# A change to a kernel

A Trainium2 kernel in raw Bass. Each change is traced through the code before it is run; then its result is given, and at the end why.

## The inputs

The reference program's inputs, by name, type and shape:

~~~text
x: float32 [32, 64, 256]
cond_1024: float32 [32, 256]
L0_cond_Wx: float32 [256, 1024]
L0_cond_Wh: float32 [256, 1024]
L0_cond_b: float32 [1024]
L0_ffn_k0: bool [512, 1024]
L0_ffn_k1: bool [1024, 1024]
L0_ffn_k2: bool [1024, 256]
L0_ffn_s0: float32 []
L0_ffn_s1: float32 []
L0_ffn_s2: float32 []
~~~

## The kernel

This version passes the check below. Lines that stand in the diff are not repeated here, as marked.

~~~python
import concourse.bass as bass
from concourse import mybir
from contextlib import ExitStack
F32 = mybir.dt.float32
F32R = mybir.dt.float32r
F16 = mybir.dt.float16
I32 = mybir.dt.int32
U32 = mybir.dt.uint32
U8 = mybir.dt.uint8
ALU = mybir.AluOpType
ACT = mybir.ActivationFunctionType
AX = mybir.AxisListType
P = 128
B = 32
T = 64
# ... lines 16 to 30 stand in the diff
        self.names = names
        self.counts = {}
    def put(self, fn, waits=(), name=None, step=1):
        if name is not None:
            role = name[0]
            self.counts[role] = self.counts.get(role, 0) + step
            assert name not in self.names, name
            self.names[name] = (role, self.counts[role])
        self.items.append((fn, tuple(waits), name, step))
    def emit(self, eng, sems):
        seen = {}
        for fn, waits, name, step in self.items:
            for w in waits:
                role, value = self.names[w]
                if seen.get(role, 0) < value:
                    seen[role] = value
                    eng.wait_ge(sems[role], value)
            ins = fn(eng)
            if name is not None:
                ins.then_inc(sems[name[0]], step)
def lstm_ffn(nc, xT_d, h0_d, wx_d, wh_d, b_d, k0_d, k1_d, k2_d, s_d, out_d):
    ctx = ExitStack()
    with ctx:
        def sb(name, shape, dt):
            return ctx.enter_context(nc.sbuf_tensor(name, shape, dt))
        def pb(name):
            return ctx.enter_context(nc.psum_tensor(name, [P, 512], F32))
# ... lines 58 to 147 stand in the diff
        dve.put(lambda e: e.tensor_scalar(sc[:, 11:14], sc[:, 8:11], -1.0, None, ALU.mult), [("sg", 1)], ("sg", 2))
        dve.put(lambda e: e.tensor_scalar(sc[:, 5:8], sc[:, 8:11], 2.0, None, ALU.mult), [("sg", 1)], ("sg", 3))
        dve.put(lambda e: e.tensor_tensor(sc[:, 14:16], sv[:, 0:2], sc[:, 5:7], ALU.mult), [("sg", 3)], ("sg", 4))
        dve.put(lambda e: e.tensor_tensor(sc[:, 14:15], sc[:, 14:15], sc[:, 15:16], ALU.mult), [("sg", 4)],
                ("sg", 5))
        dve.put(lambda e: e.scalar_tensor_tensor(sc[:, 15:16], sc[:, 14:15], 2.0 / HS, sv[:, 2:3], ALU.mult,
                                                 ALU.mult), [("sg", 5)], ("sg", 6))
        SG = [sc[:, 8 + i:9 + i] for i in range(2)]
# ... lines 156 to 163 stand in the diff
                     [("dk0", 0), ("sg", 3)], ("w0t", k))
            pool.put(lambda e, o=w0[:, k], k=k: e.tensor_scalar(o, k0[:, k, 0], SG[0], 0.0, ALU.mult, ALU.add),
                     [], ("w0t", 2 + k))
            pool.put(lambda e, o=w0[:, k], t=tmp: e.tensor_tensor(o, o.bitcast(F32), t.bitcast(F32), ALU.add),
                     [("w0t", 2 + k)], ("w0", k))
        for k in range(8):
            load(sp, ("dk1_%d" % (k % 2), k), k1w[:, k % 2], k1_d[:, k], [("w1", k - 2)] if k >= 2 else [])
# ... lines 171 to 177 stand in the diff
            n = len(tiles)
            return [tiles[n - NWK]["free"]] if n >= NWK else []
# ... lines 180 to 207 stand in the diff
                for part in range(2):
                    first, last = k == 0 and part == 0, k == nk - 1 and part == 1
                    if layer == 0:
                        w = w0[:, k, 128 * m:128 * m + 128]
                        x = hq[:, q % 2, part, k].rearrange("p t b -> p (t b)")
                        need = [("hql", 16 * q + 15), ("w0", k)]
                    else:
                        w = w1[:, k, 128 * m:128 * m + 128]
                        x = h1[:, k, part]
                        need = [("lo0", q, k), ("w1", k)]
                    atoms.append((US_PER_MM_F32R, (waits if first else []) + need, lambda w=w, x=x, first=first, last=last, need=need:
                                  pe.put(lambda e: e.matmul(bank[:, :], w, x, start=first, stop=last),
                                         (waits if first else []) + need,
                                         ("L%d" % layer, q, m) if last else None)))
            done = {"kind": "l", "q": q, "layer": layer, "m": m, "bank": bank}
            return atoms, done
        def out_tile(q, k):
            atoms = []
            for mo in range(2):
                for part in range(2):
# ... lines 228 to 234 stand in the diff
                                                            stop=last), need,
                                         ("A", q, mo) if last else
                                         ("O", q, k) if mo == 1 and part == 1 else None)))
            done = {"kind": "o", "q": q} if k == 7 else None
            return atoms, done
        def x_evac(d):
# ... lines 241 to 253 stand in the diff
            q, layer, m = d["q"], d["layer"], d["m"]
            waits = [("L%d" % layer, q, m)]
            if layer == 0 and q > 0:
                waits.append(("L1", q - 1, 7))
            if layer == 1 and m >= NH2:
                waits.append(("O", q, m - NH2))
# ... lines 260 to 283 stand in the diff
            if spec[0] == "l":
                return layer_tile(*spec[1:])
            return out_tile(*spec[1:])
        def chunk_specs(q):
            s = [("l", q, 0, m) for m in range(8)]
            for m in range(8):
                s.append(("l", q, 1, m))
                if m >= 1:
# ... lines 292 to 385 stand in the diff
            dve.put(lambda e: e.tensor_tensor(h32[:, t % 16], oP[:, :, :], tC[:, :, :], ALU.mult),
                    [("hql", t - 16)] if t >= 16 else [], ("h32", t))
            dve.put(lambda e: e.tensor_tensor(h16[:, s, :, 1], h32[:, t % 16], h16[:, s, :, 0], ALU.subtract),
                    [("h32", t)], ("hl", t))
            q, tt = t // 16, t % 16
            waits = [("h32", t)] + ([("L0", q - 2, 7)] if q >= 2 else [])
            pool.put(lambda e: e.tensor_copy(hq[:, q % 2, 0, :, tt], h32[:, tt]), waits, ("hqh", t))
            pool.put(lambda e: e.tensor_tensor(hq[:, q % 2, 1, :, tt], h32[:, tt],
                                               hq[:, q % 2, 0, :, tt].bitcast(F32), ALU.subtract),
                     [("hqh", t)], ("hql", t))
        def cost_of(spec):
            if spec[0] == "x":
                return 8 * US_PER_MM_F32
            if spec[0] == "l":
                return (4 if spec[2] == 0 else 16) * US_PER_MM_F32R
            return 4 * US_PER_MM_F32R
        gen = flow([spec for ph in phases for spec in ph] + chunk_specs(3))
        held = None
        credit = 0.0
        for t in range(T):
            lstm_pe(t)
            credit += sum(cost_of(s_) for s_ in phases[t // 16]) / 16
            ended = []
            while credit > 0.1:
                held = held or next(gen)
                cost, need, go, done = held
                if any(w not in names for w in need):
                    break
                go()
                held = None
# ... lines 416 to 428 stand in the diff
                break
            cost, need, go, done = held
            go()
# ... lines 432 to 438 stand in the diff
        sems = {r: ctx.enter_context(nc.semaphore("s_" + r)) for r in roles}
        block = ctx.enter_context(nc.Block())
        @block.sync
        def _(eng):
            sp.emit(eng, sems)
        @block.scalar
        def _(eng):
            act.emit(eng, sems)
        @block.vector
        def _(eng):
            dve.emit(eng, sems)
        @block.gpsimd
        def _(eng):
            pool.emit(eng, sems)
        @block.tensor
        def _(eng):
            pe.emit(eng, sems)
def kernel(x, cond_1024, L0_cond_Wx, L0_cond_Wh, L0_cond_b, L0_ffn_k0, L0_ffn_k1, L0_ffn_k2, L0_ffn_s0, L0_ffn_s1,
           L0_ffn_s2):
    import numpy as np
    import concourse.bacc as bacc
    from concourse.bass_utils import run_bass_kernel_spmd as run
    def gate_order(w):
        return np.concatenate([w[..., 768:1024], w[..., 0:768]], axis=-1)
    def gate_tiles(w):
        return gate_order(np.asarray(w)).reshape(2, P, NJ, 128).transpose(1, 2, 0, 3)
    def bits(k):
        return np.ascontiguousarray(np.asarray(k)).view(np.uint32)
    x = np.asarray(x)
    a = {
        "xT": x.reshape(B, NC, 4, 2, P).transpose(4, 1, 3, 2, 0).reshape(P, NC, 2, 128),
        "h0": np.asarray(cond_1024).reshape(B, 2, P).transpose(2, 1, 0),
        "wx": gate_tiles(L0_cond_Wx),
        "wh": gate_tiles(L0_cond_Wh),
        "b": gate_order(np.asarray(L0_cond_b)).reshape(NJ, P).T,
        "k0": bits(L0_ffn_k0).reshape(2, 2, P, 256).transpose(2, 1, 0, 3),
        "k1": bits(L0_ffn_k1).reshape(8, P, 256).transpose(1, 0, 2),
        "k2": bits(L0_ffn_k2).reshape(8, P, 64).transpose(1, 0, 2),
        "s": np.broadcast_to(np.stack([np.asarray(L0_ffn_s0), np.asarray(L0_ffn_s1), np.asarray(L0_ffn_s2)]),
                             (P, 3)),
    }
    nc = bacc.Bacc("TRN2", target_bir_lowering=False, num_devices=1)
    arrays, args = {}, []
    for name, v in a.items():
        v = np.ascontiguousarray(v)
        arrays["in_" + name] = v
        args.append(nc.dram_tensor("in_" + name, v.shape, mybir.dt.from_np(v.dtype), kind="ExternalInput").ap())
    args.append(nc.dram_tensor("out_y", (NQ, 2, P, 512), F32, kind="ExternalOutput").ap())
    lstm_ffn(nc, *args)
    r = run(nc, [arrays], core_ids=[0])
    got = r.results[0]["out_y"]
    return np.ascontiguousarray(got.reshape(NQ, 2, P, 16, B).transpose(4, 0, 3, 1, 2).reshape(B, T, 256))
~~~

## The check

Each version is built for the chip and then run in the instruction-level simulator with its race detector on. The run must end, and the outputs must be finite and agree with the reference within bounds. A version can fail by a data race, a semaphore race, a deadlock, NaN or inf, wrong values, a read of memory that it has not written, or a refusal by the build. The simulator fills memory that was never written with NaN and refuses most reads of bytes that still belong to an earlier tile.

## Change 1, to the kernel above

~~~diff
--- before.py
+++ after.py
@@ -16,15 +16,13 @@
 NJ = 8
 NC = T // 4
 NQ = 4
-RING = 8
-NWK = 4
-NH2 = 4
+RING = 12
+NWK = 3
+NH2 = 3
 HS = 1024.0
 US_PER_MM_F32 = 0.222
 US_PER_MM_F32R = 0.216
-HEAD_BUDGET = 2.3
-S_CAP = 3
-M_CAP = 1
+HEAD_BUDGET = 2.6
 class Engine:
     def __init__(self, names):
         self.items = []
@@ -58,90 +56,62 @@
         xT = sb("xT", [P, NC, 2, 128], F32)
         h0 = sb("h0", [P, 2, 128], F32)
         wx = sb("wx", [P, NJ, 2, 128], F32)
-        wh = sb("wh", [P, NJ, 2, 128], F32)
         w16 = sb("w16", [P, 2, NJ, 2, 128], F16)
         bias = sb("bias", [P, NJ], F32)
-        bias2 = sb("bias2", [P, 2], F32)
         sv = sb("sv", [P, 3], F32)
         sc = sb("sc", [P, 16], F32)
+        sc2 = sb("sc2", [P, 2], F32)
         sci = sb("sci", [P, 8], I32)
         w0 = sb("w0", [P, 2, 1024], F32R)
         w1 = sb("w1", [P, 8, 1024], F32R)
         w2 = sb("w2", [P, 8, 256], F32R)
         h1 = sb("h1", [P, 8, 2, 512], F32R)
         h2 = sb("h2", [P, NH2, 2, 512], F32R)
-        k0w = sb("k0", [P, 2, 2, 256], U32)
-        k1w = sb("k1", [P, 2, 256], U32)
-        k2w = sb("k2", [P, 8, 64], U32)
         xw = sb("xw", [P, RING, NJ, 128], F32)
+        wh = xw[:, 10:12].rearrange("p s (j k) c -> p (s j) k c", k=2)
         hq = sb("hq", [P, 2, 2, 2, 16, B], F32R)
         h32 = sb("h32", [P, 16, 2, B], F32)
         h16 = sb("h16", [P, 2, 2, 2, B], F16)
-        aA = sb("aA", [P, 6, B], F32)
-        aB = sb("aB", [P, 2, B], F32)
-        sA = sb("sA", [P, 6, B], F32)
-        sB = sb("sB", [P, 2, B], F32)
-        tA = sb("tA", [P, 6 * B], F32)
-        tB = sb("tB", [P, 2 * B], F32)
+        sT = sb("sT", [P, NJ, B], F32)
+        aT = sb("aT", [P, NJ, B], F32)
+        tT = sb("tT", [P, NJ * B], F32)
+        rT = sb("rT", [P, 2, 512], F32)
+        biasS = sb("biasS", [P, NJ], F32)
+        warm = sb("warm", [P, NJ], F32)
         oP = sb("oP", [P, 2, B], F32)
         vT = sb("vT", [P, 2 * B], F32)
         uT = sb("uT", [P, 2 * B], F32)
         cD = sb("cD", [P, 2 * B], F32)
         tC = sb("tC", [P, 2, B], F32)
         y = sb("y", [P, 2, 512], F32)
-        G = [pb("G0"), pb("G1")]
+        G = [pb("G0"), pb("G1"), pb("G2")]
         ACC = [pb("ACC0"), pb("ACC1")]
         WK = [pb(f"WK{i}") for i in range(NWK)]
-        k0 = k0w[:, :, :, :].bitcast(U8)
-        k1 = k1w[:, :, :].bitcast(U8)
-        k2 = k2w[:, :, :].bitcast(U8)
+        k0w = xw[:, 9].rearrange("p (k h a) c -> p k h (a c)", k=2, h=2).bitcast(U32)
+        k1w = xw[:, 8, 0:4].rearrange("p (k a) c -> p k (a c)", k=2).bitcast(U32)
+        k2w = xw[:, 8, 4:8].rearrange("p j c -> p (j c)").bitcast(U32)
+        k0 = k0w.bitcast(U8)
+        k1 = k1w.bitcast(U8)
+        k2 = k2w.bitcast(U8)
         names = {}
         pe, act, dve, pool, sp = (Engine(names) for _ in range(5))
         def load(queue, name, dst, src, waits=()):
             queue.put(lambda e, d=dst, s=src: e.dma_start(d, s), waits, name, 16)
         load(sp, ("dx0", 0), xT[:, 0], xT_d[:, 0])
+        load(act, ("db", 0), bias[:, :], b_d[:, :])
         for g in range(4):
             load(sp if g % 2 == 0 else act, ("dwx%d" % g, 0), wx[:, 2 * g:2 * g + 2], wx_d[:, 2 * g:2 * g + 2])
-        load(act, ("db", 0), bias[:, :], b_d[:, :])
+        load(act, ("ds", 0), sv[:, :], s_d[:, :])
         load(act, ("dh0", 0), h0[:, :, 0:B], h0_d)
         load(act, ("dwh0", 0), wh[:, 0:4], wh_d[:, 0:4])
         load(sp, ("dwh1", 0), wh[:, 4:8], wh_d[:, 4:8])
         load(sp, ("dx1", 0), xT[:, 1:4], xT_d[:, 1:4])
-        load(sp, ("ds", 0), sv[:, :], s_d[:, :])
-        load(sp, ("dk0", 0), k0w[:, :, :, :], k0_d)
+        load(sp, ("dk0", 0), k0w, k0_d)
         load(sp, ("dx2", 0), xT[:, 4:NC], xT_d[:, 4:NC])
-        load(sp, ("dk2", 0), k2w[:, :, :], k2_d)
+        load(sp, ("dk2", 0), k2w, k2_d)
         def x_ready(c):
             return ("dx0", 0) if c == 0 else ("dx1", 0) if c < 4 else ("dx2", 0)
         pool.put(lambda e: e.memset(h0[:, :, B:128], 0.0), (), ("h0z", 0))
-        dve.put(lambda e: e.tensor_reduce(sc[:, 0:1], wh[:, 0:4].rearrange("p a b c -> p (a b c)"), op=ALU.max,
-                                          axis=AX.X, apply_absolute_value=True), [("dwh0", 0)], ("mx", 0))
-        dve.put(lambda e: e.tensor_reduce(sc[:, 1:2], wh[:, 4:8].rearrange("p a b c -> p (a b c)"), op=ALU.max,
-                                          axis=AX.X, apply_absolute_value=True), [("dwh1", 0)], ("mx", 1))
-        dve.put(lambda e: e.tensor_tensor(sc[:, 2:3], sc[:, 0:1], sc[:, 1:2], ALU.max), [("mx", 1)], ("mx", 2))
-        pool.put(lambda e: e.partition_all_reduce(sc[:, 3:4], sc[:, 2:3], P, bass.bass_isa.ReduceOp.max),
-                 [("mx", 2)], ("amx", 0))
-        dve.put(lambda e: e.tensor_scalar(sci[:, 0:1], sc[:, 3:4].bitcast(I32), 0x7F800000, None, ALU.bitwise_and),
-                [("amx", 0)], ("sc", 0))
-        dve.put(lambda e: e.tensor_scalar(sci[:, 1:2], sci[:, 0:1], float(60 << 23), None, ALU.max),
-                [("sc", 0)], ("sc", 1))
-        dve.put(lambda e: e.tensor_scalar(sci[:, 2:3], sci[:, 1:2], -1.0, float(267 << 23), ALU.mult, ALU.add),
-                [("sc", 1)], ("sc", 2))
-        dve.put(lambda e: e.tensor_scalar(sci[:, 3:4], sci[:, 1:2], float(-(23 << 23)), None, ALU.add),
-                [("sc", 1)], ("sc", 3))
-        scale = sci[:, 2:3].bitcast(F32)
-        unscale = sci[:, 3:4].bitcast(F32)
-        dve.put(lambda e: e.tensor_scalar(sc[:, 4:5], scale, 2.0, None, ALU.mult), [("sc", 2)], ("sc", 4))
-        scale2 = sc[:, 4:5]
-        flat = "p a b c -> p (a b c)"
-        for i, (a, b, s) in enumerate(((0, 2, scale2), (2, 8, scale))):
-            src = wh[:, a:b].rearrange(flat)
-            hi = w16[:, 0, a:b].rearrange(flat)
-            lo = w16[:, 1, a:b].rearrange(flat)
-            act.put(lambda e, o=hi, s_=src, k=s: e.activation(o, s_, ACT.Copy, scale=k),
-                    [("sc", 4), ("dwh0", 0), ("dwh1", 0)], ("whi", i))
-            dve.put(lambda e, o=lo, s_=src, k=s, h=hi: e.scalar_tensor_tensor(o, s_, k, h, ALU.mult, ALU.subtract),
-                    [("whi", i)], ("wlo", i))
         dve.put(lambda e: e.tensor_scalar(sc[:, 5:8], sv[:, 0:3], 0.0, 2.0, ALU.is_ge, ALU.mult),
                 [("ds", 0)], ("sg", 0))
         dve.put(lambda e: e.tensor_scalar(sc[:, 8:11], sc[:, 5:8], -1.0, None, ALU.add), [("sg", 0)], ("sg", 1))
@@ -156,8 +126,55 @@
         NSG = [sc[:, 11 + i:12 + i] for i in range(2)]
         SG2 = [sc[:, 5 + i:6 + i] for i in range(2)]
         FAC = sc[:, 15:16]
-        dve.put(lambda e: e.tensor_scalar(bias2[:, :], bias[:, 0:2], 2.0, None, ALU.mult), [("db", 0)],
-                ("b2", 0))
+        act.put(lambda e: e.activation(warm[:, :], bias[:, :], ACT.Tanh), [("db", 0)])
+        dve.put(lambda e: e.tensor_reduce(sc[:, 0:1], wh[:, 0:4].rearrange("p a b c -> p (a b c)"), op=ALU.max,
+                                          axis=AX.X, apply_absolute_value=True), [("dwh0", 0)], ("mx", 0))
+        dve.put(lambda e: e.tensor_reduce(sc[:, 1:2], wh[:, 4:8].rearrange("p a b c -> p (a b c)"), op=ALU.max,
+                                          axis=AX.X, apply_absolute_value=True), [("dwh1", 0)], ("mx", 1))
+        dve.put(lambda e: e.tensor_tensor(sc[:, 2:3], sc[:, 0:1], sc[:, 1:2], ALU.max), [("mx", 1)], ("mx", 2))
+        pool.put(lambda e: e.partition_all_reduce(sc[:, 3:4], sc[:, 2:3], P, bass.bass_isa.ReduceOp.max),
+                 [("mx", 2)], ("amx", 0))
+        dve.put(lambda e: e.tensor_scalar(sci[:, 0:1], sc[:, 3:4].bitcast(I32), 0x7F800000, None, ALU.bitwise_and),
+                [("amx", 0)], ("sc", 0))
+        dve.put(lambda e: e.tensor_scalar(sci[:, 1:2], sci[:, 0:1], float(60 << 23), None, ALU.max),
+                [("sc", 0)], ("sc", 1))
+        for n, (mul, add) in enumerate(((-1.0, 267 << 23), (-1.0, 277 << 23), (1.0, -(24 << 23)))):
+            dve.put(lambda e, n=n, mul=mul, add=add: e.tensor_scalar(sci[:, 2 + n:3 + n], sci[:, 1:2], mul,
+                                                                     float(add), ALU.mult, ALU.add),
+                    [("sc", 1)], ("sc", 2 + n))
+        dve.put(lambda e: e.tensor_scalar(sc2[:, :], sci[:, 2:4].bitcast(F32), 2.0, None, ALU.mult), [("sc", 3)],
+                ("sc", 5))
+        scale, scale2 = sci[:, 2:3].bitcast(F32), sc2[:, 0:1]
+        gain, gain2 = sci[:, 3:4].bitcast(F32), sc2[:, 1:2]
+        flat = "p a b c -> p (a b c)"
+        for i in range(4):
+            src = wh[:, 2 * i:2 * i + 2].rearrange(flat)
+            hi = w16[:, 0, 2 * i:2 * i + 2].rearrange(flat)
+            s = scale2 if i == 0 else scale
+            if i < 2:
+                act.put(lambda e, o=hi, s_=src, k=s: e.activation(o, s_, ACT.Copy, scale=k),
+                        [("sc", 5), ("dwh0", 0), ("dwh1", 0)], ("whiA", i))
+            else:
+                pool.put(lambda e, o=hi, s_=src, k=s: e.tensor_scalar(o, s_, k, 0.0, ALU.mult, ALU.add),
+                         [("sc", 5), ("dwh1", 0)], ("whiP", i))
+        def w_lo(i):
+            src = wh[:, 2 * i:2 * i + 2].rearrange(flat)
+            hi = w16[:, 0, 2 * i:2 * i + 2].rearrange(flat)
+            lo = w16[:, 1, 2 * i:2 * i + 2].rearrange(flat)
+            s = scale2 if i == 0 else scale
+            dve.put(lambda e, o=lo, s_=src, k=s, h=hi: e.scalar_tensor_tensor(o, s_, k, h, ALU.mult, ALU.subtract),
+                    [("whiA" if i < 2 else "whiP", i)], ("wlo", i))
+        dve.put(lambda e: e.tensor_scalar(biasS[:, 0:2], bias[:, 0:2], gain2, None, ALU.mult), [("sc", 5)], None)
+        dve.put(lambda e: e.tensor_scalar(biasS[:, 2:8], bias[:, 2:8], gain, None, ALU.mult), [("db", 0)],
+                ("bs", 0))
+        w_lo(0)
+        w_lo(2)
+        w_lo(1)
+        w_lo(3)
+        def load_half(e):
+            half_gain.append(e.alloc_register("half_gain"))
+            return e.reg_load(half_gain[0], sci[0:1, 4:5])
+        half_gain = []
         for k in range(2):
             tmp = h1[:, k].rearrange("p a c -> p (a c)")
             pool.put(lambda e, o=tmp, k=k: e.tensor_scalar(o, k0[:, k, 1], NSG[0], 0.0, ALU.mult, ALU.add),
@@ -171,7 +188,7 @@
             pool.put(lambda e, k=k: e.tensor_scalar(w1[:, k], k1[:, k % 2], SG2[1], NSG[1], ALU.mult, ALU.add),
                      [("dk1_%d" % (k % 2), k)], ("w1", k))
         pool.put(lambda e: e.tensor_scalar(w2[:, :, :].rearrange("p a b -> p (a b)"),
-                                           k2[:, :, :].rearrange("p a b -> p (a b)"), 2.0, -1.0, ALU.mult,
+                                           k2, 2.0, -1.0, ALU.mult,
                                            ALU.add), [("dk2", 0)], ("w2", 0))
         tiles = []
         def bank_free():
@@ -180,28 +197,32 @@
         def x_tile(c, half):
             bank = WK[len(tiles) % NWK]
             waits = bank_free()
-            tiles.append({"free": ("xev", c, half)})
+            tiles.append({"free": ("xev%d" % half, c)})
             atoms = []
+            def mm(mi, w, m, need, first, last, name):
+                out = bank[:, 128 * mi:128 * mi + 128]
+                atoms.append((US_PER_MM_F32, need,
+                              lambda: pe.put(lambda e: e.matmul(out, w, m, start=first, stop=last,
+                                                                skip_group_check=c == 0), need, name)))
             for mi in range(4):
                 j = 4 * half + mi
-                out = bank[:, 128 * mi:128 * mi + 128]
-                ops = [(wx[:, j, k], xT[:, c, k], [x_ready(c), ("dwx%d" % (j // 2), 0)]) for k in range(2)]
-                if c == 0:
-                    ops += [(wh[:, j, k], h0[:, k], [("dwh%d" % (j // 4), 0), ("dh0", 0), ("h0z", 0)])
-                            for k in range(2)]
-                for n, (w, m, need) in enumerate(ops):
-                    last = mi == 3 and n == len(ops) - 1
-                    atoms.append((US_PER_MM_F32, (waits if n == 0 and mi == 0 else []) + need, lambda w=w, m=m, n=n, last=last, out=out, need=need, mi=mi, L=len(ops):
-                                  pe.put(lambda e: e.matmul(out, w, m, start=n == 0, stop=n == L - 1),
-                                         (waits if n == 0 and mi == 0 else []) + need,
-                                         ("X", c, half) if last else None)))
+                for k in range(2):
+                    end = k == 1 and c > 0
+                    mm(mi, wx[:, j, k], xT[:, c, k],
+                       (waits if mi == 0 and k == 0 else []) + [x_ready(c), ("dwx%d" % (j // 2), 0)],
+                       k == 0 and (mi == 0 or c > 0), end, ("X", c, half) if end and mi == 3 else None)
+            if c == 0:
+                for mi in range(4):
+                    j = 4 * half + mi
+                    for k in range(2):
+                        mm(mi, wh[:, j, k], h0[:, k], [("dwh%d" % (j // 4), 0), ("dh0", 0), ("h0z", 0)],
+                           False, k == 1 and mi == 3, ("X", 0, half) if k == 1 and mi == 3 else None)
             done = {"kind": "x", "c": c, "half": half, "bank": bank}
             return atoms, done
         def layer_tile(q, layer, m):
             bank = WK[len(tiles) % NWK]
             waits = bank_free()
-            name = ("lo%d" % layer, q, m)
-            tiles.append({"free": name})
+            tiles.append({"free": ("lo%d" % layer, q, m) if q == 3 else ("r", q, layer, m)})
             atoms = []
             nk = 2 if layer == 0 else 8
             for k in range(nk):
@@ -228,7 +249,7 @@
                     last = k == 7 and part == 1
                     need = [("lo1", q, k), ("w2", 0)]
                     if k == 0 and q > 0:
-                        need.append(("y", q - 1, mo))
+                        need.append(("yz", q - 1, mo))
                     atoms.append((US_PER_MM_F32R, need, lambda mo=mo, part=part, last=last, need=need:
                                   pe.put(lambda e: e.matmul(ACC[mo][:, :], w2[:, k, 128 * mo:128 * mo + 128],
                                                             h2[:, k % NH2, part], start=k == 0 and part == 0,
@@ -241,13 +262,22 @@
             c, half, bank = d["c"], d["half"], d["bank"]
             for mi in range(4):
                 j = 4 * half + mi
-                bv = bias2[:, j:j + 1] if j < 2 else bias[:, j:j + 1]
-                waits = [("X", c, half), ("db", 0)] + ([("b2", 0)] if j < 2 else [])
+                waits = [("X", c, half), ("bs", 0)]
                 if c >= RING:
-                    waits.append(("aB", 4 * (c - RING) + 3))
-                act.put(lambda e, mi=mi, j=j, bv=bv: e.activation(
-                    xw[:, c % RING, j], bank[:, 128 * mi:128 * mi + 128], ACT.Identity, bias=bv,
-                    scale=2.0 if j < 2 else 1.0), waits, ("xev", c, half) if mi == 3 else None)
+                    waits.append(("a2", 4 * (c - RING) + 3))
+                elif c >= 10:
+                    waits.append(("wlo", 3))
+                elif c >= 8:
+                    waits.append(("w2", 0))
+                out, src, b_ = xw[:, c % RING, j], bank[:, 128 * mi:128 * mi + 128], biasS[:, j:j + 1]
+                k = gain2 if j < 2 else gain
+                name = ("xev%d" % half, c) if mi == 3 else None
+                if c == 0 and half == 1:
+                    dve.put(lambda e, out=out, src=src, b_=b_, k=k: e.tensor_scalar(out, src, k, b_, ALU.mult,
+                                                                                    ALU.add), waits, name)
+                else:
+                    act.put(lambda e, out=out, src=src, b_=b_, k=k: e.activation(out, src, ACT.Identity, bias=b_,
+                                                                                 scale=k), waits, name)
         def l_dst(d, part):
             return h1[:, d["m"], part] if d["layer"] == 0 else h2[:, d["m"] % NH2, part]
         def l_hi(d):
@@ -260,24 +290,32 @@
             if layer == 1 and q > 0 and m < NH2:
                 waits.append(("O", q - 1, m + 8 - NH2) if m + 8 - NH2 < 7 else ("A", q - 1, 1))
             act.put(lambda e: e.activation(l_dst(d, 0), d["bank"][:, :], ACT.Relu), waits, ("hi%d" % layer, q, m))
-        def l_lo(d, half, halves):
+        def l_lo_dve(d):
+            layer = d["layer"]
+            dve.put(lambda e: e.scalar_tensor_tensor(l_dst(d, 1), d["bank"][:, :], 0.0, l_dst(d, 0).bitcast(F32),
+                                                     ALU.max, ALU.subtract),
+                    [("hi%d" % layer, d["q"], d["m"])], ("lo%d" % layer, d["q"], d["m"]))
+        r_used = []
+        def l_lo_pool(d):
             q, layer, m = d["q"], d["layer"], d["m"]
-            w = 512 // halves
-            cut = slice(half * w, half * w + w)
-            dve.put(lambda e: e.scalar_tensor_tensor(l_dst(d, 1)[:, cut], d["bank"][:, cut], 0.0,
-                                                     l_dst(d, 0)[:, cut].bitcast(F32), ALU.max, ALU.subtract),
-                    [("hi%d" % layer, q, m)], ("lo%d" % layer, q, m) if half == halves - 1 else None)
+            r = rT[:, len(r_used) % 2]
+            act.put(lambda e: e.activation(r, d["bank"][:, :], ACT.Relu), r_used[-2:-1], ("r", q, layer, m))
+            r_used.append(("lo%d" % layer, q, m))
+            pool.put(lambda e: e.tensor_tensor(l_dst(d, 1), r, l_dst(d, 0).bitcast(F32), ALU.subtract),
+                     [("r", q, layer, m)], ("lo%d" % layer, q, m))
         def y_out(q, mo):
             xin = xT[:, 4 * q:4 * q + 4, mo]
-            dve.put(lambda e: e.scalar_tensor_tensor(
-                y[:, mo].rearrange("p (a b) -> p a b", a=4), ACC[mo][:, :].rearrange("p (a b) -> p a b", a=4),
-                FAC, xin, ALU.mult, ALU.add),
-                [("A", q, mo), ("sg", 6), x_ready(4 * q + 3)] + ([("out%d" % mo, q - 1)] if q else []),
-                ("y", q, mo))
+            yv = y[:, mo].rearrange("p (a b) -> p a b", a=4)
+            waits = [("A", q, mo), ("sg", 6)] + ([("out%d" % mo, q - 1)] if q else [])
+            if q < 3:
+                act.put(lambda e: e.activation(y[:, mo], ACC[mo][:, :], ACT.Copy, scale=FAC), waits, ("yz", q, mo))
+                pool.put(lambda e: e.tensor_tensor(yv, yv, xin, ALU.add), [("yz", q, mo), x_ready(4 * q + 3)],
+                         ("y", q, mo))
+            else:
+                dve.put(lambda e: e.scalar_tensor_tensor(
+                    yv, ACC[mo][:, :].rearrange("p (a b) -> p a b", a=4), FAC, xin, ALU.mult, ALU.add),
+                    waits + [x_ready(15)], ("y", q, mo))
             sp.put(lambda e: e.dma_start(out_d[q, mo], y[:, mo]), [("y", q, mo)], ("out%d" % mo, q), 16)
-        work = []
-        for c in range(11):
-            work.append((0, [("x", c, 0), ("x", c, 1)]))
         def run(spec):
             if spec[0] == "x":
                 return x_tile(*spec[1:])
@@ -292,94 +330,95 @@
                     s.append(("o", q, m - 1))
             s.append(("o", q, 7))
             return s
-        phases = [[("x", c, h) for c in range(1, 11) for h in range(2)]]
+        x_specs = [("x", c, h) for c in range(1, NC) for h in range(2)]
+        n_head = 22
+        phases = [x_specs[:n_head]]
+        rest = x_specs[n_head:]
         for q in range(3):
             specs = chunk_specs(q)
-            extra = [("x", c, h) for c in ([11, 12], [13, 14], [15])[q] for h in range(2)]
-            at = [14, 18, 11, 20][:len(extra)]
-            for e_, i in zip(extra, sorted(at)):
-                specs.insert(i, e_)
+            mine = rest[len(rest) * q // 3:len(rest) * (q + 1) // 3]
+            for n, e_ in enumerate(mine):
+                specs.insert(10 + n * 12 // max(1, len(mine)), e_)
             phases.append(specs)
         def flow(specs):
             for spec in specs:
                 atoms, done = run(spec)
                 for n, (cost, need, go) in enumerate(atoms):
                     yield cost, need, go, (done if n == len(atoms) - 1 else None)
-        pend = []
         def start_evac(d):
             if d["kind"] == "x":
                 x_evac(d)
             elif d["kind"] == "l":
                 l_hi(d)
-                pend.append(lambda d=d: l_lo(d, 0, 2))
-                pend.append(lambda d=d: l_lo(d, 1, 2))
+                if d["q"] == 3:
+                    l_lo_dve(d)
+                else:
+                    l_lo_pool(d)
             else:
-                pend.append(lambda d=d: y_out(d["q"], 0))
-                pend.append(lambda d=d: y_out(d["q"], 1))
-        def drain(n):
-            for _ in range(min(n, len(pend))):
-                pend.pop(0)()
-        for half in range(2):
-            atoms, d = x_tile(0, half)
-            for _, _, go in atoms:
-                go()
+                y_out(d["q"], 0)
+                y_out(d["q"], 1)
+        both = [x_tile(0, half) for half in range(2)]
+        for lo, hi in ((0, 8), (8, 16)):
+            for atoms, _ in both:
+                for _, _, go in atoms[lo:hi]:
+                    go()
+        for _, d in both:
             x_evac(d)
+        act.put(load_half, [("sc", 4)])
+        GROUPS = ((0, 4), (4, 6), (6, 8))
         def lstm_pe(t):
             if t == 0:
                 return
             s = (t - 1) % 2
-            for j in range(NJ):
-                g, gj = (G[0], j) if j < 6 else (G[1], j - 6)
-                for n, (part, k) in enumerate(((0, 0), (0, 1), (1, 0), (1, 1))):
-                    need = [("hl", t - 1)] + ([("wlo", 0), ("wlo", 1)] if t == 1 else [])
-                    last = n == 3 and j in (5, 7)
-                    pe.put(lambda e, j=j, part=part, k=k, n=n, g=g, gj=gj: e.matmul(
-                        g[:, 64 * gj:64 * gj + 64], w16[:, part, j, k],
-                        h16[:, s, k].rearrange("p a b -> p (a b)"),
-                        start=n == 0, stop=n == 3),
-                        need, ("G", t, j) if last else None)
-        def gates(j0, j1):
-            g = G[0] if j0 == 0 else G[1]
-            return g[:, :].rearrange("p (j h b) -> p j h b", j=NJ, h=2)[:, 0:j1 - j0]
-        def lstm_add(t):
+            for g, (j0, j1) in enumerate(GROUPS):
+                for j in range(j0, j1):
+                    out = G[g][:, 64 * (j - j0):64 * (j - j0) + 64]
+                    for n, (part, k) in enumerate(((0, 0), (0, 1), (1, 0), (1, 1))):
+                        need = [("hl", t - 1)] + ([("wlo", j // 2)] if t == 1 and part else
+                                                  [("whiA" if j < 4 else "whiP", j // 2)] if t == 1 else [])
+                        pe.put(lambda e, j=j, part=part, k=k, n=n, out=out: e.matmul(
+                            out, w16[:, part, j, k], h16[:, s, k].rearrange("p a b -> p (a b)"),
+                            start=n == 0, stop=n == 3),
+                            need, ("G%d" % g, t) if n == 3 and j == j1 - 1 else None)
+        def lstm_gates(t):
             c, tt = t // 4, t % 4
             xs = xw[:, c % RING].rearrange("p j (t b) -> p j t b", t=4)[:, :, tt]
-            for lab, j0, j1, s_, a_ in (("A", 0, 6, sA, aA), ("B", 6, 8, sB, aB)):
-                v = gates(j0, j1)
-                dve.put(lambda e, v=v, s_=s_, j0=j0, j1=j1: e.scalar_tensor_tensor(
-                    s_[:, :, :], v[:, :, 1], unscale, xs[:, j0:j1], ALU.mult, ALU.add),
-                    [("G", t, j1 - 1), ("xev", c, 0), ("xev", c, 1)], ("s" + lab, t))
-            for lab, j0, j1, s_, a_ in (("A", 0, 6, sA, aA), ("B", 6, 8, sB, aB)):
-                v = gates(j0, j1)
-                dve.put(lambda e, v=v, s_=s_, a_=a_: e.scalar_tensor_tensor(
-                    a_[:, :, :], v[:, :, 0], unscale, s_[:, :, :], ALU.mult, ALU.add),
-                    [("s" + lab, t)], ("a" + lab, t))
+            if t == 0:
+                for g, (j0, j1) in enumerate(GROUPS):
+                    act.put(lambda e, j0=j0, j1=j1: e.activation(
+                        tT[:, B * j0:B * j1].rearrange("p (j b) -> p j b", b=B), xs[:, j0:j1], ACT.Tanh,
+                        scale=half_gain[0]), [("xev0", 0), ("xev1", 0)], ("t%d" % g, t))
+                return
+            def add(g, which):
+                j0, j1 = GROUPS[g]
+                v = G[g][:, 0:64 * (j1 - j0)].rearrange("p (j h b) -> p j h b", h=2, b=B)
+                if which == "s":
+                    dve.put(lambda e: e.tensor_tensor(sT[:, j0:j1], v[:, :, 1], xs[:, j0:j1], ALU.add),
+                            [("G%d" % g, t), ("xev0", c), ("xev1", c)], ("s%d" % g, t))
+                else:
+                    dve.put(lambda e: e.tensor_tensor(aT[:, j0:j1], v[:, :, 0], sT[:, j0:j1], ALU.add),
+                            [("s%d" % g, t)], ("a%d" % g, t))
+            for g, which in ((0, "s"), (1, "s"), (0, "a"), (1, "a"), (2, "s"), (2, "a")):
+                add(g, which)
+            for g, (j0, j1) in enumerate(GROUPS):
+                act.put(lambda e, j0=j0, j1=j1: e.activation(
+                    tT[:, B * j0:B * j1], aT[:, j0:j1].rearrange("p j b -> p (j b)"), ACT.Tanh,
+                    scale=half_gain[0]), [("a%d" % g, t)], ("t%d" % g, t))
         def lstm_rest(t):
-            c = t // 4
-            if t == 0:
-                xs = xw[:, 0].rearrange("p j (t b) -> p j t b", t=4)[:, :, 0]
-                act.put(lambda e: e.activation(tA[:, :].rearrange("p (j b) -> p j b", b=B), xs[:, 0:6], ACT.Tanh,
-                                               scale=0.5), [("xev", 0, 0), ("xev", 0, 1)], ("tA", t))
-                act.put(lambda e: e.activation(tB[:, :].rearrange("p (j b) -> p j b", b=B), xs[:, 6:8], ACT.Tanh,
-                                               scale=0.5), [], ("tB", t))
-            else:
-                act.put(lambda e: e.activation(tA[:, :], aA[:, :, :].rearrange("p j b -> p (j b)"), ACT.Tanh,
-                                               scale=0.5), [("aA", t)], ("tA", t))
-                act.put(lambda e: e.activation(tB[:, :], aB[:, :, :].rearrange("p j b -> p (j b)"), ACT.Tanh,
-                                               scale=0.5), [("aB", t)], ("tB", t))
-            drain(M_CAP)
+            lstm_gates(t)
+            tg, ti, tf, to = (tT[:, 64 * i:64 * i + 64] for i in range(4))
             vout = cD if t == 0 else vT
-            dve.put(lambda e: e.scalar_tensor_tensor(vout[:, :], tA[:, 64:128], 1.0, tA[:, 0:64], ALU.add, ALU.mult),
-                    [("tA", t)], ("D", t) if t == 0 else None)
+            dve.put(lambda e: e.scalar_tensor_tensor(vout[:, :], ti, 1.0, tg, ALU.add, ALU.mult),
+                    [("t0", t)], ("D", t) if t == 0 else None)
             if t > 0:
-                dve.put(lambda e: e.scalar_tensor_tensor(uT[:, :], tA[:, 128:192], 1.0, cD[:, :], ALU.add, ALU.mult),
-                        [("D", t - 1)], ("U", t))
+                dve.put(lambda e: e.scalar_tensor_tensor(uT[:, :], tf, 1.0, cD[:, :], ALU.add, ALU.mult),
+                        [("t1", t), ("D", t - 1)], ("U", t))
                 dve.put(lambda e: e.scalar_tensor_tensor(cD[:, :], uT[:, :], 0.5, vT[:, :], ALU.mult, ALU.add),
                         [("U", t)], ("D", t))
             act.put(lambda e: e.activation(tC[:, :, :].rearrange("p j b -> p (j b)"), cD[:, :], ACT.Tanh, scale=0.5),
                     [("D", t)], ("tC", t))
-            dve.put(lambda e: e.tensor_scalar(oP[:, :, :].rearrange("p j b -> p (j b)"), tB[:, :], HS / 2, HS / 2,
-                                              ALU.mult, ALU.add), [("tB", t)], ("oP", t))
+            dve.put(lambda e: e.tensor_scalar(oP[:, :, :].rearrange("p j b -> p (j b)"), to, HS / 2, HS / 2,
+                                              ALU.mult, ALU.add), [("t2", t)], ("oP", t))
             s = t % 2
             dve.put(lambda e: e.tensor_tensor(h16[:, s, :, 0], oP[:, :, :], tC[:, :, :], ALU.mult),
                     [("tC", t), ("oP", t)], None)
@@ -416,13 +455,9 @@
                 credit -= cost
                 if done:
                     ended.append(done)
-            if t > 0:
-                lstm_add(t)
             lstm_rest(t)
             for d in ended:
                 start_evac(d)
-            drain(S_CAP)
-        drain(len(pend))
         while True:
             held = held or next(gen, None)
             if held is None:
@@ -432,7 +467,6 @@
             held = None
             if done:
                 start_evac(done)
-                drain(len(pend))
         for mo in range(2):
             sp.put(lambda e: e.nop(), [("out%d" % mo, 3)])
         roles = sorted({v[0] for v in names.values()})
~~~

### Trace

1. The hunks, in order.
- Constants: `RING` 8→12, `NWK` 4→3, `NH2` 4→3.
- Buffers: `wh`, `k0w`, `k1w`, `k2w` become views of `xw` slots 10:12, 9, 8, 8. New `rT`, `biasS`, `warm`, `sc2`, `sT`, `aT`, `tT`; PSUM bank `G2`; loads reordered; the scale block removed here.
- Scale block re-added later, with `whiA` (ScalarE), `whiP` (GpSimd), `w_lo`, `biasS`, `load_half`.
- `w2` reads the flat `k2`.
- `x_tile`: role `xev0`/`xev1`, new flags for c = 0. `layer_tile`: free name `r` for q < 3.
- `out_tile`: waits on `yz`.
- `x_evac`: new waits, one VectorE branch.
- `l_lo_dve`, `l_lo_pool`, `y_out` split by q; roles `lo0`, `lo1`, `y`, `r`, `yz`.
- Phases, three gate groups, `lstm_gates`; `pend` and `drain` removed.

2. Space. PSUM: 3 + 2 + 3 = 8 banks, which fits. SBUF per partition: `xw` +16384, `wh` −8192, `h2` −4096, the k buffers −8192, `rT` +4096, small tiles under 100. The net is near zero.

3. Aliases in `xw`. One slot is 8×128 fp32. `k0w` is 2×2×256 words, one slot. `k1w` is 2×256 words, j 0:4 of slot 8; `k2w` is 512 words, j 4:8. `wh` is 2048 words, slots 10 and 11.
- Can evacuation of c = 8, 9 overwrite the keys early? It waits `("w2", 0)`, which GpSimd issues after all `w0t` and `w1` reads; that closes it.
- For c = 10, 11, `("wlo", 3)` is the fourth `wlo` count (order 0, 2, 1, 3). Those four wait on `whiA` and `whiP`, so the VectorE, ScalarE and GpSimd readers are finished. The TensorE reads of `wh` belong to c = 0 and precede `("X", 10, half)`; the Trainium skill, "PSUM — Partial Sum Buffer", states that matmuls complete in program order.
- For c ≥ 12, `("a2", 4*(c-12)+3)`: t = 3 for c = 12, t = 15 for c = 15. `a2` waits `s2`, the last VectorE reader of `xs` in that step.

4. Do the flags of c = 0 accumulate correctly? `start` is `k == 0 and (mi == 0 or c > 0)`, so only the first matmul in the bank clears the bits. Columns of mi = 1..3 find clear bits, overwrite at k = 0, and add afterwards. The `wh` matmuls with `first=False` add onto set bits. The halves use WK0 and WK1, so interleaving `atoms[0:8]` and `atoms[8:16]` mixes no bank. The sum is right.

5. Bank conflict in the c = 0, half 1 evacuation: only VectorE reads WK1, after `("X", 0, 1)`. Role `xev1` gets its first increment from VectorE and later ones from ScalarE. The next half-1 tile, x(1,1), is tile 3, in WK0, freed by `("xev0", 0)`, not by `("xev1", 0)`. Its ScalarE evacuation is issued after the t = 0 gate activations, which wait `("xev1", 0)` on the ScalarE queue. The two increments are therefore ordered.

6. Scales. With E the exponent of the maximum, `scale` is 2^(140−E), `gain` 2^(150−E), the register 2^(E−151). The old `unscale` was 2^(E−150), so `gain` × `unscale` = 1 and the register equals 0.5 × `unscale`. The tanh argument (G + gain·x)·2^(E−151) matches the old one. `load_half` waits `("sc", 4)`, the writer of `sci[:, 4:5]`. `biasS[:, 0:2]` reads `bias` with only `("sc", 5)`; that count descends from `dwh0`, a different DMA than `db`, and the `("db", 0)` wait on VectorE comes one instruction later. Completion of `dwh0` does not state that `db` landed, so this read is a possible race. Whether a register is accepted as `scale` the Trainium skill does not say.

7. `l_lo_pool`, by hand. `r_used[-2:-1]` is empty for calls 0 and 1, and for call n names the `lo` of call n−2, the reader of the same `rT` slot; that reuse is ordered. GpSimd reads `r` and `l_dst(d, 0)` waiting only `r`, which follows `hi` on the FIFO ScalarE queue. GpSimd touches SBUF only. The bank is freed by `r`, its last reader.

8. Roles with two incrementing engines. `lo0` counts 1..24 come from GpSimd (q = 0..2), 25..32 from VectorE (q = 3). Can count 25 be reached early? `hi0(3,0)` waits `("L1", 2, 7)`, whose matmuls need `("lo0", 2, 7)` = 24. Ordered. `lo1`: `lo1(3,0)` waits `hi1(3,0)`, after `("L1", 3, 0)`, which TensorE issues after `o(2,7)`, which waited `("lo1", 2, 7)`. Ordered.

9. Role `y`. Counts 1..6 are GpSimd (`("y", 2, 0)` = 5, `("y", 2, 1)` = 6), and `("y", 3, 0)` = 7 is VectorE. It waits `("A", 3, 0)`, `("sg", 6)`, `("out0", 2)`. `("out0", 2)` follows count 5 only. `A` follows `("yz", 2, 1)`, which precedes the GpSimd add, not its completion. Does another chain cover count 6? Chunk 2 ends near t = 63. If `y_out(2, 1)` is put before the last `hql`, then `L0(3, ·)` waiting `("hql", 63)` covers it through the GpSimd queue. The schedule decides where `o(2,7)` lands.

10. Schedule. The first atom of L0(3,0) needs `("hql", 63)`, unnamed until `lstm_rest(63)`. Phase 3 holds chunk 2 plus x specs, and the credit sums to its full cost at t = 63, with the loop stopping at credit ≤ 0.1, below one atom (0.216). The last atoms of `o(2,7)` need `("lo1", 2, 7)`, which the evacuation of L1(2,7) names at t = 63 at the earliest, so they go in the closing `while True` loop. The order in the step is `lstm_rest(t)`, then `start_evac(d)`, and that loop follows both, so `y_out(2, ·)` is put after `hql(63)`. Lines using `HEAD_BUDGET` are not printed among those shown; no printed line uses it.

11. GpSimd work after `("y", 2, 1)`: q = 3 uses `l_lo_dve` and the VectorE `y_out`, so nothing follows it on GpSimd. Its only waiter is the SP store `("out1", 2)`. `y_out(3, 0)` does not wait `out1`. So the VectorE increment making 7 and the GpSimd increment making 6 are unordered. The SP wait `y ≥ 6` can be met by 5 plus the VectorE increment, a wait that different increments can meet. In time the GpSimd add comes first by far, but no semaphore orders the pair.

12. Remaining places. `o(3,0)` waits `("yz", 2, mo)`, which exists. G banks: the next step's matmuls wait `hl`, after all VectorE adds. `aT` rewrites at t+1 follow `hl(t)`, after `tC` and `oP`, hence after `t0..t2`. `x_ready(15)` is `dx2`. The name check for c ≥ 12 in phase 1 needs `a2` at t = 3, 7, long present.

13. Weighing. The earliest suspect is step 6: the VectorE read of `bias[:, 0:2]` with no path to `("db", 0)`. `db` and `dwh0` share the ScalarE queue, but the Trainium skill, "DMA: Bandwidth & Descriptors", states that completion is not FIFO per issuing engine. Earlier VectorE waits on DMAs or other engines are `ds`, `dwh0`, `dwh1`, `amx` only, and the ScalarE `db` wait in `warm` comes after those DMAs are issued. The missing order holds on every schedule and is met in the prologue, before the `y` semaphore fault at the end. The forecast is a data race on `bias`, with the semaphore race second.

Verdict before the run: it fails with a data race (chance of passing: 30 in 100).

### Result

The version failed with a data race.

~~~text
PsumBankConflict: PSUM bank conflict (core 0): PE WRITE(WK0) and the earlier Activation READ(WK0) both use PSUM bank 5, partitions 0-31, and nothing orders them: the earlier instruction is Activation instruction #29 and engine PE is only synchronized with Activation instructions through #25.
Prior Instruction I-138 : ACT Activation out=[dt.float32@xw_set+1920:[[12288, 128], [1, 128]]] in=[dt.float32@WK0_set+384:[[512, 128], [1, 128]], dt.float32@biasS_set+7:[[8, 128], [1, 1]], dt.float32@sci_set+3:[[8, 128], [1, 1]], 0] func=ActivationFunctionType.Identity  update:S[s_xev1]++1
Current Instruction I-3478 :  PE Matmult out=[dt.float32@WK0_set:[[512, 128], [1, 128]]] in=[dt.float32@xT_set+768:[[4096, 128], [1, 128]], dt.float32@wx_set:[[2048, 128], [1, 128]]] start_tensor_calc=True stop_tensor_calc=False tile_size=(128, 128) tile_position=(0, 0) 
~~~

## Why change 1 failed

Another version passed the same check. Against the failing version (the hunks that bear on the fault; 4 others are left out):

~~~diff
--- before.py
+++ after.py
@@ -24,13 +24,15 @@
 US_PER_MM_F32R = 0.216
 HEAD_BUDGET = 2.6
 class Engine:
-    def __init__(self, names):
+    def __init__(self, names, owner):
+        self.owner = owner
         self.items = []
         self.names = names
         self.counts = {}
     def put(self, fn, waits=(), name=None, step=1):
         if name is not None:
             role = name[0]
+            assert self.owner.setdefault(role, self) is self, role
             self.counts[role] = self.counts.get(role, 0) + step
             assert name not in self.names, name
             self.names[name] = (role, self.counts[role])
@@ -93,8 +95,8 @@
         k0 = k0w.bitcast(U8)
         k1 = k1w.bitcast(U8)
         k2 = k2w.bitcast(U8)
-        names = {}
-        pe, act, dve, pool, sp = (Engine(names) for _ in range(5))
+        names, owner = {}, {}
+        pe, act, dve, pool, sp = (Engine(names, owner) for _ in range(5))
         def load(queue, name, dst, src, waits=()):
             queue.put(lambda e, d=dst, s=src: e.dma_start(d, s), waits, name, 16)
         load(sp, ("dx0", 0), xT[:, 0], xT_d[:, 0])
@@ -191,13 +193,17 @@
                                            k2, 2.0, -1.0, ALU.mult,
                                            ALU.add), [("dk2", 0)], ("w2", 0))
         tiles = []
+        def xev(c, half):
+            return ("xevD", 0) if (c, half) == (0, 1) else ("xev%d" % half, c)
+        def lo_of(layer, q, m):
+            return (("loD%d" if q == 3 else "lo%d") % layer, q, m)
         def bank_free():
             n = len(tiles)
             return [tiles[n - NWK]["free"]] if n >= NWK else []
         def x_tile(c, half):
             bank = WK[len(tiles) % NWK]
             waits = bank_free()
-            tiles.append({"free": ("xev%d" % half, c)})
+            tiles.append({"free": xev(c, half)})
             atoms = []
             def mm(mi, w, m, need, first, last, name):
                 out = bank[:, 128 * mi:128 * mi + 128]
@@ -271,7 +277,7 @@
                     waits.append(("w2", 0))
                 out, src, b_ = xw[:, c % RING, j], bank[:, 128 * mi:128 * mi + 128], biasS[:, j:j + 1]
                 k = gain2 if j < 2 else gain
-                name = ("xev%d" % half, c) if mi == 3 else None
+                name = xev(c, half) if mi == 3 else None
                 if c == 0 and half == 1:
                     dve.put(lambda e, out=out, src=src, b_=b_, k=k: e.tensor_scalar(out, src, k, b_, ALU.mult,
                                                                                     ALU.add), waits, name)
@@ -310,12 +316,12 @@
             if q < 3:
                 act.put(lambda e: e.activation(y[:, mo], ACC[mo][:, :], ACT.Copy, scale=FAC), waits, ("yz", q, mo))
                 pool.put(lambda e: e.tensor_tensor(yv, yv, xin, ALU.add), [("yz", q, mo), x_ready(4 * q + 3)],
-                         ("y", q, mo))
+                         ("yD" if q == 3 else "y", q, mo))
             else:
                 dve.put(lambda e: e.scalar_tensor_tensor(
                     yv, ACC[mo][:, :].rearrange("p (a b) -> p a b", a=4), FAC, xin, ALU.mult, ALU.add),
-                    waits + [x_ready(15)], ("y", q, mo))
-            sp.put(lambda e: e.dma_start(out_d[q, mo], y[:, mo]), [("y", q, mo)], ("out%d" % mo, q), 16)
+                    waits + [x_ready(15)], ("yD" if q == 3 else "y", q, mo))
+            sp.put(lambda e: e.dma_start(out_d[q, mo], y[:, mo]), [("yD" if q == 3 else "y", q, mo)], ("out%d" % mo, q), 16)
         def run(spec):
             if spec[0] == "x":
                 return x_tile(*spec[1:])
@@ -387,14 +393,14 @@
                 for g, (j0, j1) in enumerate(GROUPS):
                     act.put(lambda e, j0=j0, j1=j1: e.activation(
                         tT[:, B * j0:B * j1].rearrange("p (j b) -> p j b", b=B), xs[:, j0:j1], ACT.Tanh,
-                        scale=half_gain[0]), [("xev0", 0), ("xev1", 0)], ("t%d" % g, t))
+                        scale=half_gain[0]), [xev(0, 0), xev(0, 1)], ("t%d" % g, t))
                 return
             def add(g, which):
                 j0, j1 = GROUPS[g]
                 v = G[g][:, 0:64 * (j1 - j0)].rearrange("p (j h b) -> p j h b", h=2, b=B)
                 if which == "s":
                     dve.put(lambda e: e.tensor_tensor(sT[:, j0:j1], v[:, :, 1], xs[:, j0:j1], ALU.add),
-                            [("G%d" % g, t), ("xev0", c), ("xev1", c)], ("s%d" % g, t))
+                            [("G%d" % g, t), xev(c, 0), xev(c, 1)], ("s%d" % g, t))
                 else:
                     dve.put(lambda e: e.tensor_tensor(aT[:, j0:j1], v[:, :, 0], sT[:, j0:j1], ALU.add),
                             [("s%d" % g, t)], ("a%d" % g, t))
~~~

The fault is in the code: `self.counts = {}` belongs to each `Engine`, while `names` and the semaphore are shared per role. A role incremented from two engines therefore gets wrong wait values. In the original kernel only ScalarE incremented `xev`.

After the change, VectorE names `("xev1", 0)` with value 1. ScalarE starts its own count, so `("xev1", 1)` also gets 1, although its increment takes `s_xev1` to 2.

With `NWK = 3`, tiles 0, 3 and 6 share WK0.
- Tile 3 is x(1,1). Its last evacuation is I-138 (`xw_set+1920` = slot 1, j = 7).
- Tile 6 is x(3,0). Its first matmul is I-3478 (`xT_set+768` = 3 × 256), and `bank_free()` gives it `("xev1", 1)`.
- Tile 4 already made TensorE wait for value 1 under `("xev1", 0)`. So `seen.get(role, 0) < value` is false for tile 6, no wait is emitted, and the write is unordered with ScalarE's read.

The repair cures the fault. `xev()` gives the VectorE evacuation its own role `xevD`, so `("xev1", 1)` = 1 is ScalarE's own first increment. The `owner.setdefault` assert refuses any role shared between engines.

A chip would be exposed too. The Trainium skill, "PSUM — Partial Sum Buffer", states that two engines in one bank and quadrant at once raise a collision error and read wrong data.

The trace in hindsight. Wrong cause: a race on `bias` was blamed. Step 5 examined `xev1`, ordered its increments and never computed the values.
- Step 8, "25..32 from VectorE": the values are 1..8, already met by GpSimd's 24. The same holds for `lo1`, so neither "Ordered" protects the q = 3 waits (not run).
- Step 9, "`("y", 3, 0)` = 7": it is 1. The q = 3 stores get no wait, a further fault beside step 11's, which stands because the SP wait for `("y", 2, 1)` is still 6 (neither was run); `yD` removes both.
- Step 13, "met in the prologue": nothing was reported there, and no printed hunk of the passing version touches the line. `dwh0` likely covers `db`: both span 128 partitions on one queue, with strongly ordered increments. The pass settles nothing about the chip.

Step 10 needed no left-out line: the listing and the diff together print the whole kernel, and no line uses `HEAD_BUDGET`. Step 12 misstates the name check: it tests only the `need` lists of the matmuls, not the `a2` waits of `x_evac`, and phase 1 holds c = 12 alone (t = 3). The build accepted the register `scale`.

To carry over. When a change moves some increments of a semaphore role to a second engine, read where the helper keeps its counter and recompute each name's wait value, including waits that the emitter drops as already seen.
